# A change to a kernel

A Trainium2 kernel in Tile for eight cores. Each change is traced through the code before it is run; then its result is given, and at the end why.

## The inputs

From the reference program:

~~~python
kernel_name = 'mk_xattn_ffn_d2_seqx_r4_84fccd'
~~~

The reference program's inputs, by name, type and shape, before any split over the cores:

~~~text
x: bfloat16 [16, 128, 512]
ctx_512: bfloat16 [16, 128, 128]
L0_xattn_Wq: bfloat16 [512, 512]
L0_xattn_Wkv_expand: bfloat16 [1024, 128]
L0_xattn_Wout: bfloat16 [512, 512]
L0_ffn_Wg: bfloat16 [8, 512]
L0_ffn_W1: bfloat16 [8, 256, 512]
L0_ffn_W2: bfloat16 [8, 512, 256]
L0_ffn_W3: bfloat16 [8, 256, 512]
L0_ffn_bias: bfloat16 [8]
L1_ffn_gate_w: bfloat16 [2816, 512]
L1_ffn_down_w: bfloat16 [512, 1408]
L1_ffn_gate_norm_w: bfloat16 [512]
L1_ffn_down_norm_w: bfloat16 [1408]
~~~

## The kernel

This version passes the check below.

~~~python
from concourse import mybir
import concourse.bass as bass
from concourse.masks import make_identity
DT = mybir.dt
AF = mybir.ActivationFunctionType
ALU = mybir.AluOpType
AX = mybir.AxisListType
BF = DT.bfloat16
F32 = DT.float32
ALL = ("core_a", "core_b", "hbm")
GROUPS = [list(range(8))]
EPS = 1e-5
NEG = -1.0e30
MAGIC = 12582912.0
def input_shard_spec():
    return {
        "x": (ALL, None, None),
        "ctx_512": (ALL, None, None),
        "L1_ffn_gate_w": (ALL, None),
        "L1_ffn_down_w": (ALL, None),
    }
class Task:
    def __init__(self, gen, prio, ready):
        self.gen, self.prio, self.ready = gen, prio, ready
        self.done = None
        self.req = self.got = None
        self.eng, self.end = None, 0
class Order:
    LAT = 200
    LAT_SAME = 130
    TICK = 3413
    HANDICAP = {"dve": 700}
    T_WARM = 3000
    def __init__(self, banks):
        self.free = {}
        self.banks = {i: 0 for i in range(banks)}
        self.tasks = []
        self.cur = None
        self.cols = {}
        self.warm = None
    def spawn(self, gen, prio):
        t = Task(gen, prio, self.cur.ready + self.LAT if self.cur else 0)
        self.tasks.append(t)
        prev, self.cur = self.cur, t
        self._next(t)
        self.cur = prev
        return t
    def rel(self, *banks):
        for i in banks:
            self.banks[i] = self.cur.ready + self.LAT
    def _next(self, t):
        try:
            got, t.got = t.got, None
            t.req = t.gen.send(got)
        except StopIteration:
            t.done = t.ready + self.LAT
            self.tasks.remove(t)
    def start(self, t):
        k, v = t.req[:2]
        if k == "join":
            return max(t.ready, v.done) if v.done is not None else None
        if k == "until":
            return max(t.ready, v)
        lat = 0 if t.eng is None else self.LAT_SAME if k == t.eng else self.LAT
        st = max(t.ready, t.end + lat, self.free.get(k, 0))
        if len(t.req) > 2:
            n = t.req[2]
            return max(st, sorted(self.banks.values())[n - 1]) if len(self.banks) >= n else None
        return st
    def pick(self, *options):
        return min(options, key=lambda o: max(self.cur.ready + self.LAT, self.free.get(o[0], 0)) + o[1] + self.HANDICAP.get(o[0], 0))
    def pe_time(self, st, cols):
        i = int(st // self.TICK)
        self.cols[i] = self.cols.get(i, 0) + cols
        return cols * (0.53 if self.cols.get(i - 1, 0) > 3060 else 0.84)
    def keep_warm(self, st):
        t = max(self.free.get("pe", 0), self.T_WARM)
        while t + 500 < st:
            t += self.pe_time(t, 512)
            self.warm()
    def run(self):
        while self.tasks:
            best = None
            for t in self.tasks:
                st = self.start(t)
                if st is None:
                    continue
                key = (st + 60 * t.prio, t.prio)
                if best is None or key < best[0]:
                    best = (key, st, t)
            assert best is not None, "no chain can go on"
            _, st, t = best
            k, v = t.req[:2]
            if len(t.req) > 2:
                t.got = sorted(self.banks, key=self.banks.get)[:t.req[2]]
                for i in t.got:
                    del self.banks[i]
            if k in ("join", "until"):
                t.ready = st
            else:
                if k == "pe":
                    if self.warm:
                        self.keep_warm(st)
                    v = self.pe_time(st, v)
                self.free[k] = st + v
                t.eng, t.end = k, st + v
                t.ready = st + v
            self.cur = t
            self._next(t)
        self.cur = None
def kernel(tc, ins, outs):
    with (
        tc.sbuf_pool(name="const", bufs=1) as cp,
        tc.psum_pool(name="ps", bufs=1) as ps,
        tc.manual_schedule(),
    ):
        emit(tc, ins, outs, cp, ps)
def emit(tc, ins, outs, cp, ps):
    nc = tc.nc
    out = outs[0]
    od = Order(7)
    exps = set()
    def sb(shape, dt, name, tag=None, bufs=1):
        return cp.tile(shape, dt, name=name, tag=tag or name, bufs=bufs)
    x_all = sb([128, 2, 512], BF, "x_all")
    ctx_all = sb([128, 2, 128], BF, "ctx_all")
    wg_n = sb([8, 512], BF, "wg_n")
    bias_b = sb([128, 8], BF, "bias_b")
    gn_b = sb([128, 512], BF, "gn_b")
    dn_b = sb([128, 1408], BF, "dn_b")
    early = sb([128, 6144], BF, "early", tag="G0")
    wqT = early[:, 0:2048].rearrange("p (a f) -> p a f", a=4)
    woT = early[:, 2048:4096].rearrange("p (a f) -> p a f", a=4)
    wkvT = early[:, 4096:5120]
    kT = early[:, 5120:6144].rearrange("p (a f) -> p a f", a=4)
    ctxT = sb([128, 256], BF, "ctxT")
    gT = sb([128, 4, 352], BF, "gT")
    dT = sb([128, 11, 64], BF, "dT")
    junk = sb([128, 1408], BF, "junk", tag="hgn0")
    ld, ldt, ld2 = nc.sync.dma_start, nc.sync.dma_start_transpose, nc.scalar.dma_start
    ld(out=x_all[:], in_=ins["x"].rearrange("b s f -> s b f"))
    ldt(out=wqT, in_=ins["L0_xattn_Wq"][:, :])
    ldt(out=ctxT[:], in_=ins["ctx_512"].rearrange("b s l -> (b s) l"))
    ldt(out=wkvT, in_=ins["L0_xattn_Wkv_expand"][:, :])
    ld2(out=ctx_all[:], in_=ins["ctx_512"].rearrange("b s l -> s b l"))
    ldt(out=woT, in_=ins["L0_xattn_Wout"][:, :])
    ld2(out=wg_n[:], in_=ins["L0_ffn_Wg"][:, :])
    ld2(out=bias_b[:], in_=ins["L0_ffn_bias"][:].unsqueeze(0).broadcast_to([128, 8]))
    T_X, T_WQ, T_WKV, T_WO, T_WG = 3000, 5000, 6400, 8500, 5000
    T_L0 = 7900
    ident = sb([128, 128], BF, "ident")
    make_identity(nc, ident[:])
    ones_f = sb([128, 128], F32, "ones_f")
    nc.vector.memset(ones_f[:], 1.0)
    ab = sb([128, 2], F32, "ab")
    nc.vector.memset(ab[:], 0.0)
    mhalf = sb([128, 2], F32, "mhalf")
    nc.vector.memset(mhalf[:], -0.5)
    mask_qk = sb([128, 128], BF, "mask_qk")
    mask_kq = sb([128, 128], BF, "mask_kq")
    iota8 = sb([128, 2, 8], F32, "iota8")
    biasp = sb([128, 8], F32, "biasp")
    sel8 = sb([128, 8], F32, "sel8")
    sel = sb([128, 8, 128], BF, "sel")
    sel_e = sb([8, 8, 128], BF, "sel_e")
    nm0 = [[sb([128, 128], BF, f"nm0_{b}{u}") for u in range(2)] for b in range(2)]
    nm1 = [[sb([128, 128], BF, f"nm1_{b}{u}") for u in range(4)] for b in range(2)]
    v0 = [sb([128, 16, 33], BF, f"v0_{b}") for b in range(2)]
    v1 = [sb([128, 8, 17], BF, f"v1_{b}") for b in range(2)]
    cpad = [sb([128, 2, 4, 2, 2, 2, 16], BF, f"cpad{b}", tag=f"hg{b}") for b in range(2)]
    def const_early():
        yield ("pool", 400)
        nc.gpsimd.memset(mask_qk[:], 0.0)
        nc.gpsimd.affine_select(out=mask_qk[:], in_=mask_qk[:], compare_op=ALU.is_ge, fill=NEG,
                                base=0, pattern=[[-1, 128]], channel_multiplier=1)
        yield ("dve", 1300)
        nc.vector.tensor_reduce(sel8[:], ident[:].rearrange("p (j s) -> p s j", j=4)[:, 0:8, :], axis=AX.X, op=ALU.add)
        nc.vector.tensor_copy(sel[:], sel8[:].unsqueeze(2).broadcast_to([128, 8, 128]))
        nc.vector.tensor_copy(sel_e[:], ident[0:8, 0:8].unsqueeze(2).broadcast_to([8, 8, 128]))
        yield ("dve", 800)
        for b in range(2):
            for t in nm0[b]:
                nc.vector.memset(t[:].bitcast(F32), 0.0)
            nc.vector.memset(v0[b][:, :, 32:33], 1.0)
    def const_late():
        yield ("pool", 400)
        nc.gpsimd.memset(mask_kq[:], 0.0)
        nc.gpsimd.affine_select(out=mask_kq[:], in_=mask_kq[:], compare_op=ALU.is_ge, fill=NEG,
                                base=0, pattern=[[1, 128]], channel_multiplier=-1)
        yield ("pool", 240)
        for i in range(8):
            nc.gpsimd.memset(iota8[:, :, i:i + 1], float(i))
        for b in range(2):
            yield ("pool", 600)
            for t in nm1[b]:
                nc.gpsimd.memset(t[:], 0.0)
            nc.gpsimd.memset(v1[b][:, :, 16:17], 1.0)
            yield ("pool", 900)
            nc.gpsimd.memset(cpad[b][:], 0.0)
        yield ("until", 8000)
        for b in range(2):
            yield ("pool", 230)
            nc.gpsimd.tensor_copy(v1[b][:, :, 0:16], ctx_all[:, b, :].rearrange("p (h d) -> p h d", h=8))
            for i in range(2):
                for jj in range(2):
                    yield ("pool", 230)
                    nc.gpsimd.tensor_copy(cpad[b][:, i, :, :, jj, i, :],
                                          ctx_all[:, b, :].rearrange("p (c a d) -> p c a d", c=4, a=2))
    def bank(i, shape=(128, 512), dt=F32):
        return ps.tile(list(shape), dt, name=f"bk{i}", tag=f"bk{i}", bufs=1)
    warm_bank = bank(7)
    def warm():
        nc.tensor.matmul(warm_bank[:], ident[:], sel[:, 0:4, :], start=True, stop=True)
    od.warm = warm
    def evac(eng, dst, src):
        (nc.scalar.copy if eng == "act" else nc.vector.tensor_copy)(dst, src)
    def transp(dst_fn, src_fn, n, rows, eng="act"):
        for i0 in range(0, n, 4):
            m = min(4, n - i0)
            (k,) = yield ("pe", 128 * m, 1)
            t = bank(k, (128, 4, 128), BF)
            for i in range(m):
                nc.tensor.transpose(t[:, i, 0:rows], src_fn(i0 + i), ident[0:rows, 0:rows])
            yield (eng, 480 if eng == "act" else 331)
            evac(eng, dst_fn(i0, m), t[:, 0:m, 0:rows])
            od.rel(k)
    wgT = sb([128, 4, 8], BF, "wgT")
    def prep_kv():
        yield ("until", T_WKV)
        for m in range(0, 4, 2):
            (kb,) = yield ("pe", 512, 1)
            t = bank(kb)
            for i in range(2):
                nc.tensor.matmul(t[:, i * 256:(i + 1) * 256], wkvT[:, (m + i) * 128:(m + i + 1) * 128], ctxT[:], start=True, stop=True)
            yield ("act", 480)
            nc.scalar.copy(kT[:, m:m + 2, :], t[:].rearrange("p (a t) -> p a t", a=2))
            od.rel(kb)
        for b in range(2):
            od.spawn(prep_v(b), 1 + b)
    def prep_v(b):
        (kb,) = yield ("pe", 512, 1)
        t = bank(kb)
        nc.tensor.matmul(t[:], ctxT[:, b * 128:(b + 1) * 128], wkvT[:, 512:1024], start=True, stop=True)
        yield ("act", 480)
        nc.scalar.copy(v0[b][:, :, 0:32], t[:].rearrange("p (h d) -> p h d", h=16))
        od.rel(kb)
    def prep_wg():
        yield ("until", T_WG)
        (kb,) = yield ("pe", 100, 1)
        t = bank(kb, (128, 4, 8), BF)
        for c in range(4):
            nc.tensor.transpose(t[:, c, :], wg_n[:, c * 128:(c + 1) * 128], ident[0:8, 0:8])
        yield ("act", 80)
        nc.scalar.copy(wgT[:], t[:])
        od.rel(kb)
        yield ("pool", 80)
        nc.gpsimd.tensor_scalar(biasp[:], bias_b[:], 0.5, None, ALU.add)
    KP = [sb([128, 4, 2, 128], BF, f"KP{b}") for b in range(2)]
    def prep_l1():
        yield ("join", t_late)
        for b in range(2):
            cview = cpad[b][:].rearrange("p i c a jj ii d -> p i c (a jj ii d)")
            for i in range(2):
                (kb,) = yield ("pe", 512, 1)
                t = bank(kb, (128, 4, 128), BF)
                for c in range(4):
                    nc.tensor.transpose(t[:, c, :], cview[:, i, c, :], ident[:])
                yield ("act", 480)
                nc.scalar.activation(KP[b][:, :, i, :], t[:], AF.Copy, scale=0.25)
                od.rel(kb)
    gq = sb([128, 2, 4, 176], BF, "gq")
    dq = sb([128, 11, 64], BF, "dq")
    wmean = sb([128, 2], F32, "wmean")
    wscale = sb([128, 2], F32, "wscale")
    mysum = sb([128, 2], F32, "mysum")
    allsum = sb([128, 8, 2], F32, "allsum")
    gall, dall = [], []
    def quant_sums():
        yield ("until", T_D)
        yield ("act", 1400)
        nc.scalar.activation(junk[:], gT[:].rearrange("p a b -> p (a b)"), AF.Abs, accum_out=ab[:, 0:1])
        yield ("dve", 750)
        nc.vector.tensor_reduce(ab[:, 1:2], dT[:].rearrange("p a b -> p (a b)"), axis=AX.X, op=ALU.add, apply_absolute_value=True)
        (kb,) = yield ("pe", 30, 1)
        t = bank(kb)
        nc.tensor.matmul(t[:, 0:2], ones_f[:], ab[:], start=True, stop=True)
        yield ("dve", 70)
        nc.vector.tensor_copy(mysum[:], t[:, 0:2])
        od.rel(kb)
        yield ("pool", 1000)
        with tc.collective(replica_groups=GROUPS, shared_outs=[allsum[:]], sems=1) as cc:
            inc = cc.remote_dma_broadcast_einops(allsum[:], mysum[:], remote_sem=cc.sems[0], repeat="R p f -> S p R f")
            cc.wait_inc(cc.sems[0], inc, acquire=[allsum[:]])
    def quant_weights():
        yield ("join", t_sums)
        yield ("until", T_D + 7500)
        yield ("dve", 300)
        nc.vector.tensor_reduce(wmean[:], allsum[:].rearrange("p r f -> p f r"), axis=AX.X, op=ALU.add)
        nc.vector.tensor_scalar(wmean[:, 0:1], wmean[:, 0:1], 1.0 / (2816 * 512), 1e-5, ALU.mult, ALU.max)
        nc.vector.tensor_scalar(wmean[:, 1:2], wmean[:, 1:2], 1.0 / (1408 * 512), 1e-5, ALU.mult, ALU.max)
        nc.vector.reciprocal(wscale[:], wmean[:])
        for (d, src, i, n) in ((gq[:], gT[:].rearrange("p c (h n) -> p h c n", h=2), 0, 430), (dq[:], dT[:], 1, 250)):
            yield ("dve", n)
            nc.vector.tensor_scalar(d, src, wscale[:, i:i + 1], 192.0, ALU.mult, ALU.add)
            yield ("dve", n)
            nc.vector.tensor_scalar(d, d, 192.0, -1.0, ALU.subtract, ALU.max)
            yield ("dve", n)
            nc.vector.tensor_scalar(d, d, 1.0, None, ALU.min)
    def gather_weights():
        yield ("join", t_quant)
        yield ("pool", 200)
        gall.extend(sb([128, 8, 4, 176], BF, f"gall{h}", tag=f"G{h}") for h in range(2))
        dall.append(sb([128, 8, 11, 64], BF, "dall"))
        v = [g[:].rearrange("p r c n -> p r (c n)") for g in gall] + [dall[0][:].rearrange("p r c n -> p r (c n)")]
        src = [gq[:, h].rearrange("p c n -> p (c n)") for h in range(2)] + [dq[:].rearrange("p c n -> p (c n)")]
        with tc.collective(replica_groups=GROUPS, shared_outs=v, sems=3) as cc:
            incs = [cc.remote_dma_broadcast_einops(v[i], src[i], remote_sem=cc.sems[i], repeat="R p f -> S p R f") for i in range(3)]
            for i in range(3):
                cc.wait_inc(cc.sems[i], incs[i], acquire=[v[i]])
    EG = ((0,), (1,), (2, 3), (4, 5), (6, 7))
    w1T, w3T, w2T, T_E = {}, {}, {}, {}
    def load_moe():
        t0 = T_L0
        for g in EG:
            n, e0 = len(g), g[0]
            a = sb([128, 4, 256 * n], BF, f"w1T{e0}")
            ldt(out=a[:], in_=ins["L0_ffn_W1"][e0:e0 + n].rearrange("e f h -> (e f) h"))
            c = sb([128, 4, 256 * n], BF, f"w3T{e0}")
            ldt(out=c[:], in_=ins["L0_ffn_W3"][e0:e0 + n].rearrange("e f h -> (e f) h"))
            d = sb([128, 2, 512 * n], BF, f"w2T{e0}")
            ldt(out=d[:], in_=ins["L0_ffn_W2"][e0:e0 + n].rearrange("e f h -> (e f) h"))
            t0 += 3 * (896 * n + 280)
            for i, e in enumerate(g):
                w1T[e] = a[:, :, i * 256:(i + 1) * 256]
                w3T[e] = c[:, :, i * 256:(i + 1) * 256]
                w2T[e] = d[:, :, i * 512:(i + 1) * 512]
                T_E[e] = t0 + 900
    load_moe()
    ldt(out=gT[:], in_=ins["L1_ffn_gate_w"][:, :])
    ldt(out=dT[:], in_=ins["L1_ffn_down_w"][:, :])
    ld(out=gn_b[:], in_=ins["L1_ffn_gate_norm_w"][:].unsqueeze(0).broadcast_to([128, 512]))
    ld(out=dn_b[:], in_=ins["L1_ffn_down_norm_w"][:].unsqueeze(0).broadcast_to([128, 1408]))
    T_D = T_E[7] + 2600
    def sm(b, shape, name, dt=F32, bufs=2):
        return sb(shape, dt, f"{name}{b}", bufs=bufs)
    def ln_stats(b, xt):
        st = sm(b, [128, 6], "bnst")
        yield ("dve", 600)
        nc.vector.bn_stats(st[:], xt)
        mv = sm(b, [128, 2], "bnmv")
        yield ("dve", 75)
        nc.vector.bn_aggr(mv[:], st[:])
        return mv
    def layernorm(b, xt, src=None, after=None):
        mv = yield from ln_stats(b, xt if src is None else src)
        r = sm(b, [128, 2], "rstd")
        yield ("dve", 70)
        nc.vector.tensor_scalar(r[:, 1:2], mv[:, 1:2], EPS, None, ALU.add)
        yield ("pool", 510)
        nc.gpsimd.tensor_tensor(r[:, 0:1], r[:, 1:2], mhalf[:, 0:1], ALU.pow)
        if after:
            yield ("join", after)
        xn = sb([128, 512], BF, f"xn{b}")
        yield ("dve", 400)
        nc.vector.tensor_scalar(xn[:], xt, mv[:, 0:1], r[:, 0:1], ALU.subtract, ALU.mult)
        return xn
    def xT_of(b, xn, name, eng="act"):
        xnT = sb([128, 4, 128], BF, f"{name}{b}")
        yield from transp(lambda i0, m: xnT[:], lambda i: xn[:, i * 128:(i + 1) * 128], 4, 128, eng)
        return xnT
    def maxima(js, nm, S, ks):
        for jj, j in enumerate(js):
            yield ("dve", 600)
            nc.vector.tensor_reduce(nm[:, 32 * j:32 * j + 4], S[jj][:].rearrange("p (m k) -> p m k", m=4), axis=AX.X, op=ALU.max, negate=True)
            if jj == 0:
                od.rel(ks[0])
    def max_T(b, u, nm, k, pr):
        mT = sb([128, 128], BF, f"mT{b}{u}")
        t = bank(k, (128, 128), BF)
        def out():
            yield ("act", 160)
            nc.scalar.copy(mT[:], t[:])
            od.rel(k)
        yield ("pe", 128)
        nc.tensor.transpose(t[:], nm[:], ident[:])
        return mT, od.spawn(out(), pr)
    def sub_max(u, js, S, mT):
        yield ("pe", 600)
        for s in range(4):
            for jj, j in enumerate(js):
                r = slice(32 * j, 32 * j + 32)
                nc.tensor.matmul(S[jj][:, s * 128:(s + 1) * 128], sel[r, s, :], mT[r, :], start=False, stop=(s == 3), skip_group_check=True)
    def unit0(b, u, qT, P, o, pr):
        kb = kT[:, :, b * 128:(b + 1) * 128]
        js = (2 * u, 2 * u + 1)
        nm = nm0[b][u]
        def scores(left, right, m, stop):
            ks = yield ("pe", 1500, 2)
            S = [bank(k) for k in ks]
            for t in S:
                nc.tensor.matmul(t[:].rearrange("p (a t) -> p a t", a=4), ident[:], m[:].unsqueeze(1).broadcast_to([128, 4, 128]),
                                 start=True, stop=False, skip_group_check=True)
            for m in range(4):
                for jj, j in enumerate(js):
                    r = slice(32 * j, 32 * j + 32)
                    nc.tensor.matmul(S[jj][:, m * 128:(m + 1) * 128], left[r, m, :], right[r, m, :], start=False, stop=stop and m == 3, skip_group_check=True)
            return ks, S
        ks, S = yield from scores(qT, kb, mask_qk, True)
        yield from maxima(js, nm, S, ks)
        mT, tm = yield from max_T(b, u, nm, ks[1], pr)
        ks, S = yield from scores(kb, qT, mask_kq, False)
        yield ("join", tm)
        yield from sub_max(u, js, S, mT)
        for jj in range(2):
            yield ("act", 480)
            nc.scalar.activation(P[:, u, jj].rearrange("p m q -> p (m q)"), S[jj][:], AF.Exp)
        od.rel(ks[1])
        t = bank(ks[0])
        tv = t[:, 0:264].rearrange("p (m j d) -> p m j d", m=4, j=2)
        yield ("pe", 350)
        for m in range(4):
            for jj, j in enumerate(js):
                nc.tensor.matmul(tv[:, m, jj, :], P[:, u, jj, m, :], v0[b][:, 4 * m + j, :], start=True, stop=True)
        rc = sm(b, [128, 4, 2], "rc0")
        yield ("dve", 120)
        nc.vector.reciprocal(rc[:], tv[:, :, :, 32])
        yield ("dve", 340)
        nc.vector.tensor_tensor(o[:].rearrange("p (m j d) -> p m j d", m=4, j=4)[:, :, 2 * u:2 * u + 2, :], tv[:, :, :, 0:32],
                                rc[:].unsqueeze(3).broadcast_to([128, 4, 2, 32]), ALU.mult)
        od.rel(ks[0])
    def unit1(b, u, xnT, P, o1, x2, x3, pr):
        hf, pp = u // 2, u % 2
        js = (2 * pp, 2 * pp + 1)
        nm = nm1[b][u]
        ks = yield ("pe", 800, 2)
        S = [bank(k) for k in ks]
        for c2 in range(2):
            for jj, j in enumerate(js):
                r = slice(32 * j, 32 * j + 32)
                nc.tensor.matmul(S[jj][:, c2 * 256:(c2 + 1) * 256], xnT[r, hf * 2 + c2, :], KP[b][r, hf * 2 + c2, :, :], start=True, stop=True)
        yield from maxima(js, nm, S, ks)
        mT, tm = yield from max_T(b, u, nm, ks[1], pr)
        ks = yield ("pe", 800, 2)
        S = [bank(k) for k in ks]
        for s in range(4):
            c, i = hf * 2 + s // 2, s % 2
            for jj, j in enumerate(js):
                r = slice(32 * j, 32 * j + 32)
                nc.tensor.matmul(S[jj][:, s * 128:(s + 1) * 128], KP[b][r, c, i, :], xnT[r, c, :], start=(s == 0), stop=False, skip_group_check=True)
        yield ("join", tm)
        yield from sub_max(u, js, S, mT)
        for jj in range(2):
            yield ("act", 480)
            nc.scalar.activation(P[:, u, jj].rearrange("p m q -> p (m q)"), S[jj][:], AF.Exp)
        od.rel(ks[1])
        t = bank(ks[0])
        tv = t[:, 0:136].rearrange("p (c j i d) -> p c j i d", c=2, j=2, i=2)
        yield ("pe", 350)
        for c2 in range(2):
            for jj, j in enumerate(js):
                for i in range(2):
                    h = (hf * 2 + c2) * 8 + 2 * j + i
                    nc.tensor.matmul(tv[:, c2, jj, i, :], P[:, u, jj, c2 * 2 + i, :], v1[b][:, h // 4, :], start=True, stop=True)
        rc = sm(b, [128, 2, 4], "rc1")
        tw = t[:, 0:136].rearrange("p (c w d) -> p c w d", c=2, w=4)
        yield ("dve", 120)
        nc.vector.reciprocal(rc[:], tw[:, :, :, 16])
        yield ("dve", 210)
        exps.discard((b, u))
        part = lambda a: a[:].rearrange("p (c w d) -> p c w d", c=4, w=8)[:, 2 * hf:2 * hf + 2, 4 * pp:4 * pp + 4, :]
        nc.vector.tensor_tensor(part(o1), tw[:, :, :, 0:16], rc[:].unsqueeze(3).broadcast_to([128, 2, 4, 16]), ALU.mult)
        od.rel(ks[0])
        eng, n = od.pick(("pool", 320), ("dve", 200))
        yield (eng, n)
        (nc.gpsimd if eng == "pool" else nc.vector).tensor_tensor(part(x3), part(o1), part(x2), ALU.add)
    def router(b, xnT, ewB, pr):
        (kb,) = yield ("pe", 100, 1)
        t = bank(kb)
        for c in range(4):
            nc.tensor.matmul(t[:, 0:8], xnT[:, c, :], wgT[:, c, :], start=(c == 0), stop=(c == 3))
        rw = sm(b, [128, 8], "rw")
        yield ("act", 70)
        nc.scalar.activation(rw[:], t[:, 0:8], AF.Tanh, scale=0.5)
        od.rel(kb)
        sc, m8, i8, w8, s = (sm(b, [128, 8], n, DT.uint32 if n == "i8" else F32) for n in ("sc", "m8", "i8", "rwa", "rws"))
        oh, w = (sm(b, [128, 2, 8], n) for n in ("oh", "rwb"))
        yield ("dve", 77)
        nc.vector.scalar_tensor_tensor(sc[:], rw[:], 0.5, biasp[:], ALU.mult, ALU.add)
        yield ("dve", 77)
        nc.vector.max(m8[:], sc[:])
        yield ("dve", 77)
        nc.vector.max_index(i8[:], m8[:], sc[:])
        yield ("dve", 77)
        nc.vector.tensor_scalar(rw[:], rw[:], 1.00000012, None, ALU.add)
        yield ("dve", 77)
        nc.vector.tensor_tensor(oh[:], iota8[:], i8[:, 0:2].unsqueeze(2).broadcast_to([128, 2, 8]), ALU.is_equal)
        yield ("dve", 77)
        nc.vector.tensor_tensor(w[:], oh[:], rw[:].unsqueeze(1).broadcast_to([128, 2, 8]), ALU.mult)
        yield ("dve", 160)
        nc.vector.tensor_reduce(s[:, 0:1], w[:].rearrange("p k e -> p (k e)"), axis=AX.X, op=ALU.add)
        nc.vector.tensor_tensor(w8[:], w[:, 0, :], w[:, 1, :], ALU.add)
        yield ("dve", 77)
        nc.vector.reciprocal(s[:, 1:2], s[:, 0:1])
        ew = sm(b, [128, 8], "ew", BF)
        yield ("dve", 133)
        nc.vector.tensor_scalar(ew[:], w8[:], s[:, 1:2], None, ALU.mult)
        (kb,) = yield ("pe", 128, 1)
        tb = bank(kb, (8, 128), BF)
        nc.tensor.transpose(tb[:], ew[:], ident[:])
        ewT = sm(b, [8, 128], "ewT", BF)
        yield ("act", 160)
        nc.scalar.copy(ewT[:], tb[:])
        od.rel(kb)
        for g in range(2):
            (k,) = yield ("pe", 512, 1)
            t = bank(k)
            for i in range(4):
                nc.tensor.matmul(t[:, i * 128:(i + 1) * 128], sel_e[:, g * 4 + i, :], ewT[:], start=True, stop=True)
            yield ("act", 480)
            nc.scalar.copy(ewB[:, g * 4:(g + 1) * 4, :], t[:].rearrange("p (a t) -> p a t", a=4))
            od.rel(k)
    def expert_tail(b, e, t, kb, ewB, macc, rt, prev):
        th = sb([128, 256], F32, f"th{b}", bufs=3)
        yield ("act", 270)
        nc.scalar.activation(th[:], t[:, 0:256], AF.Tanh, scale=0.5)
        h3 = sb([128, 256], BF, f"h3{b}", bufs=4)
        def half3():
            yield ("act", 270)
            nc.scalar.activation(h3[:], t[:, 256:512], AF.Copy, scale=0.5)
        t3 = od.spawn(half3(), b + 1.1)
        sl = sb([128, 256], BF, f"sl{b}", bufs=4)
        yield ("dve", 335)
        nc.vector.scalar_tensor_tensor(sl[:], th[:], 1.0, t[:, 0:256], ALU.add, ALU.mult)
        yield ("join", t3)
        od.rel(kb)
        yield ("join", rt)
        g = sb([128, 2, 128], BF, f"g{b}", bufs=3)
        gw = sb([128, 2, 128], BF, f"gw{b}", bufs=3)
        for o, i, w in ((g, h3[:].rearrange("p (f t) -> p f t", f=2), ewB[:, e, :].unsqueeze(1).broadcast_to([128, 2, 128])),
                        (gw, g[:], sl[:].rearrange("p (f t) -> p f t", f=2))):
            eng, n = od.pick(("pool", 620), ("dve", 200))
            yield (eng, n)
            (nc.gpsimd if eng == "pool" else nc.vector).tensor_tensor(o[:], i, w, ALU.mult)
        if prev is not None:
            yield ("join", prev)
        if e == 0:
            macc.extend((yield ("pe", 1024, 1)))
            macc.append(bank(macc[0]))
        else:
            yield ("pe", 1024)
        for f in range(2):
            nc.tensor.matmul(macc[1][:], gw[:, f, :], w2T[e][:, f, :], start=(e == 0 and f == 0), stop=(e == 7 and f == 1))
    def act_quant(b, m, r):
        mm = sm(b, [128, 1], "mm")
        yield ("dve", 130)
        nc.vector.tensor_scalar(mm[:], m, r, 1e-5, ALU.mult, ALU.max)
        s = sm(b, [128, 1], "qs")
        yield ("dve", 75)
        nc.vector.reciprocal(s[:], mm[:])
        yield ("dve", 130)
        nc.vector.tensor_scalar(s[:], s[:], r, 127.0, ALU.mult, ALU.mult)
        return mm, s
    def quant_part(b, dst, src, s, qf, o, n):
        eng, ns = od.pick(("act", n + 150), ("dve", n // 2 + 60))
        yield (eng, ns)
        if eng == "act":
            nc.scalar.activation(qf[:, o:o + n], src[:, o:o + n], AF.Copy, scale=s[:], bias=MAGIC)
        else:
            nc.vector.tensor_scalar(qf[:, o:o + n], src[:, o:o + n], s[:], MAGIC, ALU.mult, ALU.add)
        yield ("dve", n // 2 + 60)
        nc.vector.tensor_scalar(dst[:, o:o + n], qf[:, o:o + n], MAGIC, 127.0, ALU.subtract, ALU.min)
    def batch(b, pr):
        yield ("until", T_X)
        xn = yield from layernorm(b, x_all[:, b, :])
        xnT = yield from xT_of(b, xn, "xnT", "dve")
        yield ("until", T_WQ)
        (kb,) = yield ("pe", 2048, 1)
        t = bank(kb)
        for m in range(4):
            for c in range(4):
                nc.tensor.matmul(t[:, m * 128:(m + 1) * 128], wqT[:, c, m * 128:(m + 1) * 128], xnT[:, c, :], start=(c == 0), stop=(c == 3))
        qT = sb([128, 4, 128], BF, f"qT{b}")
        yield ("act", 480)
        nc.scalar.activation(qT[:], t[:].rearrange("p (a t) -> p a t", a=4), AF.Copy, scale=32.0 ** -0.5)
        od.rel(kb)
        yield ("join", t_kv)
        P = sb([128, 2, 2, 4, 128], BF, f"P0{b}", tag=f"big{b}")
        o = sb([128, 512], BF, f"o0{b}")
        us = [od.spawn(unit0(b, u, qT, P, o, pr + 0.1 * u), pr + 0.1 * u) for u in range(2)]
        for u in us:
            yield ("join", u)
        oT = yield from xT_of(b, o, "oT", "act")
        yield ("until", T_WO)
        (kb,) = yield ("pe", 2560, 1)
        t = bank(kb)
        nc.tensor.matmul(t[:], ident[:], x_all[:, b, :], start=True, stop=False)
        for c in range(4):
            nc.tensor.matmul(t[:], oT[:, c, :], woT[:, c, :], start=False, stop=(c == 3))
        x1 = sb([128, 512], F32, f"x1_{b}", tag=f"xa{b}")
        def keep():
            yield ("act", 480)
            nc.scalar.copy(x1[:], t[:])
            od.rel(kb)
        tx = od.spawn(keep(), pr)
        xn = yield from layernorm(b, x1[:], t[:], tx)
        xnT = yield from xT_of(b, xn, "moe_xT", "act")
        ewB = sb([128, 8, 128], BF, f"ewB{b}")
        yield ("join", t_wg)
        rt = od.spawn(router(b, xnT, ewB, pr), pr - 8)
        macc = []
        prev = None
        tails = []
        for e in range(8):
            yield ("until", T_E[e])
            (kb,) = yield ("pe", 2048, 1)
            t = bank(kb)
            for wi, wT in enumerate((w1T[e], w3T[e])):
                for f in range(2):
                    s = wi * 2 + f
                    for c in range(4):
                        nc.tensor.matmul(t[:, s * 128:(s + 1) * 128], wT[:, c, f * 128:(f + 1) * 128], xnT[:, c, :], start=(c == 0), stop=(c == 3))
            prev = od.spawn(expert_tail(b, e, t, kb, ewB, macc, rt, prev), pr)
            tails.append(prev)
        yield ("join", prev)
        x2 = sb([128, 512], F32, f"x2_{b}", tag=f"xb{b}")
        yield ("dve", 600)
        nc.vector.tensor_tensor(x2[:], macc[1][:], x1[:], ALU.add)
        od.rel(macc[0])
        xn = yield from layernorm(b, x2[:])
        xnT = yield from xT_of(b, xn, "xnT", "act")
        yield ("join", t_l1)
        P = sb([128, 4, 2, 4, 128], BF, f"P1{b}", tag=f"big{b}")
        o1 = sb([128, 512], F32, f"o1{b}")
        x3 = sb([128, 512], F32, f"x3_{b}", tag=f"xa{b}")
        us = [od.spawn(unit1(b, u, xnT, P, o1, x2, x3, pr + 0.1 * u), pr + 0.1 * u) for u in range(4)]
        for u in us:
            yield ("join", u)
        yield ("join", t_gather)
        mv = yield from ln_stats(b, x3[:])
        def factor():
            yield ("dve", 70)
            nc.vector.tensor_scalar(rr[:, 1:2], mv[:, 1:2], 1.0 + EPS, EPS * EPS, ALU.mult, ALU.add)
            yield ("pool", 510)
            nc.gpsimd.tensor_tensor(rr[:, 0:1], rr[:, 1:2], mhalf[:, 0:1], ALU.pow)
        rr = sm(b, [128, 2], "rr")
        tf = od.spawn(factor(), pr)
        xg = sb([128, 512], F32, f"xg{b}")
        yield ("dve", 600)
        nc.vector.scalar_tensor_tensor(xg[:], x3[:], mv[:, 0:1], gn_b[:], ALU.subtract, ALU.mult)
        m = sm(b, [128, 1], "mx")
        yield ("dve", 600)
        nc.vector.tensor_reduce(m[:], xg[:], axis=AX.X, op=ALU.max, apply_absolute_value=True)
        yield ("join", tf)
        mm, s = yield from act_quant(b, m[:], rr[:, 0:1])
        qf = sb([128, 1408], F32, f"qf{b}", tag=f"big{b}")
        q = sb([128, 512], BF, f"q{b}", tag=f"o0{b}")
        yield from quant_part(b, q, xg, s, qf, 0, 512)
        cg = sm(b, [128, 1], "cg")
        yield ("dve", 130)
        nc.vector.tensor_scalar(cg[:], mm[:], wmean[:, 0:1], 1.0 / 127.0, ALU.mult, ALU.mult)
        cgs = sm(b, [128, 2], "cgs")
        yield ("dve", 260)
        nc.vector.tensor_scalar(cgs[:, 0:1], cg[:], 0.5, None, ALU.mult)
        nc.vector.tensor_scalar(cgs[:, 1:2], cg[:], cg[:], 0.5, ALU.mult, ALU.mult)
        qT = yield from xT_of(b, q, "oT", "act")
        hg = sb([128, 1408], BF, f"hgx{b}", tag=f"hg{b}")
        hgn = sb([128, 1408], BF, f"hgn{b}")
        jk = sb([128, 352], BF, f"jk{b}")
        ss = sm(b, [128, 4], "ss4")
        mx4 = sm(b, [128, 4], "mx4")
        def seg(R4):
            c = slice(R4 * 352, R4 * 352 + 352)
            def square():
                yield ("act", 440)
                nc.scalar.activation(jk[:], hg[:, c], AF.Square, accum_out=ss[:, R4:R4 + 1])
            sq = od.spawn(square(), pr + 0.5)
            yield ("pool", 720)
            nc.gpsimd.tensor_tensor(hgn[:, c], hg[:, c], dn_b[:, c], ALU.mult)
            yield ("dve", 430)
            nc.vector.tensor_reduce(mx4[:, R4:R4 + 1], hgn[:, c], axis=AX.X, op=ALU.max, apply_absolute_value=True)
            yield ("join", sq)
        def chunk_tail(t, kb, R4, h):
            o = R4 * 352 + h * 176
            if not exps:
                sl = sb([128, 176], F32, f"fth{b}", tag=f"th{b}", bufs=3)
                yield ("act", 300)
                nc.scalar.activation(sl[:], t[:, 0:176], AF.Silu, scale=cg[:])
                yield ("dve", 315)
                nc.vector.scalar_tensor_tensor(hg[:, o:o + 176], t[:, 176:352], cg[:], sl[:], ALU.mult, ALU.mult)
            else:
                th = sb([128, 176], F32, f"fth{b}", tag=f"th{b}", bufs=3)
                yield ("act", 300)
                nc.scalar.activation(th[:], t[:, 0:176], AF.Tanh, scale=cgs[:, 0:1])
                h3 = sb([128, 176], F32, f"fh3{b}", tag=f"fh3{b}", bufs=3)
                def half3():
                    yield ("act", 300)
                    nc.scalar.activation(h3[:], t[:, 176:352], AF.Copy, scale=cgs[:, 1:2])
                t3 = od.spawn(half3(), b + 1.1)
                sl = sb([128, 176], F32, f"fsl{b}", tag=f"fsl{b}", bufs=3)
                yield ("dve", 250)
                nc.vector.scalar_tensor_tensor(sl[:], th[:], 1.0, t[:, 0:176], ALU.add, ALU.mult)
                yield ("join", t3)
                eng, n = od.pick(("pool", 420), ("dve", 230))
                yield (eng, n)
                (nc.gpsimd if eng == "pool" else nc.vector).tensor_tensor(hg[:, o:o + 176], sl[:], h3[:], ALU.mult)
            od.rel(kb)
            if h == 1:
                yield from seg(R4)
        tails = []
        for h in range(2):
            for R4 in range(4):
                if len(tails) >= 3:
                    yield ("join", tails[-3])
                (kb,) = yield ("pe", 1408, 1)
                t = bank(kb)
                for gi in range(2):
                    for c in range(4):
                        nc.tensor.matmul(t[:, gi * 176:(gi + 1) * 176], qT[:, c, :], gall[h][:, R4 + 4 * gi, c, :], start=(c == 0), stop=(c == 3))
                tails.append(od.spawn(chunk_tail(t, kb, R4, h), pr))
        for t in tails:
            yield ("join", t)
        hv = sm(b, [128, 4], "hv")
        rh = sm(b, [128, 1], "rh")
        def factor2():
            yield ("dve", 77)
            nc.vector.tensor_reduce(hv[:, 0:1], ss[:], axis=AX.X, op=ALU.add)
            yield ("dve", 73)
            nc.vector.tensor_scalar(hv[:, 1:2], hv[:, 0:1], 1.0 / 1408.0, EPS, ALU.mult, ALU.add)
            yield ("pool", 510)
            nc.gpsimd.tensor_tensor(rh[:], hv[:, 1:2], mhalf[:, 0:1], ALU.pow)
        tf = od.spawn(factor2(), pr)
        yield ("dve", 77)
        nc.vector.tensor_reduce(hv[:, 2:3], mx4[:], axis=AX.X, op=ALU.max)
        yield ("join", tf)
        mm2, s = yield from act_quant(b, hv[:, 2:3], rh[:])
        hq = sb([128, 1408], BF, f"hq{b}", tag=f"w2T{2 + 2 * b}")
        hqT = sb([128, 11, 128], BF, f"hqT{b}", tag=f"w1T{2 + 2 * b}")
        def qpart(o, n):
            yield from quant_part(b, hq, hgn, s, qf, o, n)
            k = o // 128
            yield from transp(lambda i0, m: hqT[:, k:k + m, :], lambda i: hq[:, (k + i) * 128:(k + i + 1) * 128], n // 128, 128, "act")
        ts = [od.spawn(qpart(o, n), pr + 0.01 * o / 512) for o, n in ((0, 512), (512, 512), (1024, 384))]
        cd = sm(b, [128, 1], "cd")
        yield ("dve", 130)
        nc.vector.tensor_scalar(cd[:], mm2[:], wmean[:, 1:2], 1.0 / 127.0, ALU.mult, ALU.mult)
        res = sb([128, 2, 256], BF, f"res{b}", tag=f"xn{b}")
        for q_ in ts:
            yield ("join", q_)
        every = sb([128, 2, 8, 256], BF, f"every{b}", tag=f"big{b}")
        for hf in range(2):
            (kb,) = yield ("pe", 256 * 11, 1)
            t = bank(kb)
            for c in range(11):
                nc.tensor.matmul(t[:, 0:256].rearrange("p (r n) -> p r n", r=4), hqT[:, c, :], dall[0][:, 4 * hf:4 * hf + 4, c, :], start=(c == 0), stop=(c == 10))
            od.spawn(finish(b, hf, t, kb, cd, x3, res, every), pr)
    def finish(b, hf, t, kb, cd, x3, res, every):
        c = slice(256 * hf, 256 * hf + 256)
        yield ("dve", 400)
        nc.vector.scalar_tensor_tensor(res[:, hf, :], t[:, 0:256], cd[:], x3[:, c], ALU.mult, ALU.add)
        od.rel(kb)
        yield ("pool", 1000)
        with tc.collective(replica_groups=GROUPS, shared_outs=[every[:, hf]], sems=1) as cc:
            inc = cc.remote_dma_broadcast_einops(every[:, hf], res[:, hf, :], remote_sem=cc.sems[0], repeat="R p f -> S p R f")
            cc.wait_inc(cc.sems[0], inc, acquire=[every[:, hf]])
        nc.sync.dma_start(out=out.rearrange("(r b) s f -> b s r f", b=2)[b][:, :, c], in_=every[:, hf])
    od.spawn(const_early(), 0.5)
    t_late = od.spawn(const_late(), 4)
    t_kv = od.spawn(prep_kv(), 1)
    t_wg = od.spawn(prep_wg(), 3)
    t_l1 = od.spawn(prep_l1(), 5)
    t_sums = od.spawn(quant_sums(), -5)
    t_quant = od.spawn(quant_weights(), -5)
    t_gather = od.spawn(gather_weights(), 0)
    exps.update((b, u) for b in range(2) for u in range(4))
    for b in range(2):
        od.spawn(batch(b, 1 + b), 1 + b)
    od.run()
~~~

## The check

Each version is built for the chip and then run in the instruction-level simulator with its race detector on. The run must end, and the outputs must be finite and agree with the reference within bounds. A version can fail by a data race, a semaphore race, a deadlock, NaN or inf, wrong values, a read of memory that it has not written, or a refusal by the build. The simulator fills memory that was never written with NaN and refuses most reads of bytes that still belong to an earlier tile. Tile gives a tile its slot at its first write; tiles of one tag take their slots in the order in which the code first writes them, while other ready work may be reordered; a deadlock over slots is found when the kernel is built. The race detector takes semaphore waits and drains, with what follows from them, as order. Queue order serves between TensorE's matmuls and transposes, except in the row-tile case below; on another engine it does not order a compute instruction's write after an earlier compute instruction's read, whatever the distance. It also counts as data races, when nothing orders them, two engines on one PSUM bank and 32-partition quadrant, reads included; two matmuls from different row tiles of one tiling mode into one bank and quadrant; and two Pool instructions in which different Q7 cores both read or both write the same 16 partitions, the cores being counted from each operand's start partition. A wait on an engine's compute instruction covers its earlier compute instructions. Most reads of SBUF or PSUM bytes last written under another tensor's name are refused, padding included.

## Change 1, to the kernel above

~~~diff
--- before.py
+++ after.py
@@ -29,7 +29,9 @@
     LAT = 200
     LAT_SAME = 130
     TICK = 3413
-    HANDICAP = {"dve": 700}
+    WEIGHT = 30
+    YIELD = 0.0
+    HANDICAP = {"dve": 250}
     T_WARM = 3000
     def __init__(self, banks):
         self.free = {}
@@ -80,16 +82,15 @@
             self.warm()
     def run(self):
         while self.tasks:
-            best = None
-            for t in self.tasks:
-                st = self.start(t)
-                if st is None:
-                    continue
-                key = (st + 60 * t.prio, t.prio)
-                if best is None or key < best[0]:
-                    best = (key, st, t)
-            assert best is not None, "no chain can go on"
-            _, st, t = best
+            ready = [(st + self.WEIGHT * t.prio, t.prio, i, st) for i, t in enumerate(self.tasks) if (st := self.start(t)) is not None]
+            assert ready, "no chain can go on"
+            _, prio, i, st = min(ready)
+            k, v = self.tasks[i].req[:2]
+            if k in ("pe", "act", "dve", "pool"):
+                rivals = [r for r in ready if self.tasks[r[2]].req[0] == k and r[1] < prio and r[3] < st + self.YIELD * v]
+                if rivals:
+                    _, prio, i, st = min(rivals, key=lambda r: (r[1], r[3]))
+            t = self.tasks[i]
             k, v = t.req[:2]
             if len(t.req) > 2:
                 t.got = sorted(self.banks, key=self.banks.get)[:t.req[2]]
@@ -385,7 +386,7 @@
         nc.tensor.transpose(t[:], nm[:], ident[:])
         return mT, od.spawn(out(), pr)
     def sub_max(u, js, S, mT):
-        yield ("pe", 600)
+        yield ("pe", 720)
         for s in range(4):
             for jj, j in enumerate(js):
                 r = slice(32 * j, 32 * j + 32)
@@ -395,7 +396,7 @@
         js = (2 * u, 2 * u + 1)
         nm = nm0[b][u]
         def scores(left, right, m, stop):
-            ks = yield ("pe", 1500, 2)
+            ks = yield ("pe", 1740, 2)
             S = [bank(k) for k in ks]
             for t in S:
                 nc.tensor.matmul(t[:].rearrange("p (a t) -> p a t", a=4), ident[:], m[:].unsqueeze(1).broadcast_to([128, 4, 128]),
@@ -417,7 +418,7 @@
         od.rel(ks[1])
         t = bank(ks[0])
         tv = t[:, 0:264].rearrange("p (m j d) -> p m j d", m=4, j=2)
-        yield ("pe", 350)
+        yield ("pe", 520)
         for m in range(4):
             for jj, j in enumerate(js):
                 nc.tensor.matmul(tv[:, m, jj, :], P[:, u, jj, m, :], v0[b][:, 4 * m + j, :], start=True, stop=True)
@@ -455,7 +456,7 @@
         od.rel(ks[1])
         t = bank(ks[0])
         tv = t[:, 0:136].rearrange("p (c j i d) -> p c j i d", c=2, j=2, i=2)
-        yield ("pe", 350)
+        yield ("pe", 520)
         for c2 in range(2):
             for jj, j in enumerate(js):
                 for i in range(2):
@@ -523,12 +524,12 @@
         th = sb([128, 256], F32, f"th{b}", bufs=3)
         yield ("act", 270)
         nc.scalar.activation(th[:], t[:, 0:256], AF.Tanh, scale=0.5)
-        h3 = sb([128, 256], BF, f"h3{b}", bufs=4)
+        h3 = sb([128, 256], BF, f"h3{b}", bufs=6)
         def half3():
             yield ("act", 270)
             nc.scalar.activation(h3[:], t[:, 256:512], AF.Copy, scale=0.5)
         t3 = od.spawn(half3(), b + 1.1)
-        sl = sb([128, 256], BF, f"sl{b}", bufs=4)
+        sl = sb([128, 256], BF, f"sl{b}", bufs=6)
         yield ("dve", 335)
         nc.vector.scalar_tensor_tensor(sl[:], th[:], 1.0, t[:, 0:256], ALU.add, ALU.mult)
         yield ("join", t3)
@@ -612,6 +613,8 @@
         tails = []
         for e in range(8):
             yield ("until", T_E[e])
+            if e >= 6:
+                yield ("join", tails[e - 6])
             (kb,) = yield ("pe", 2048, 1)
             t = bank(kb)
             for wi, wT in enumerate((w1T[e], w3T[e])):
@@ -633,10 +636,16 @@
         o1 = sb([128, 512], F32, f"o1{b}")
         x3 = sb([128, 512], F32, f"x3_{b}", tag=f"xa{b}")
         us = [od.spawn(unit1(b, u, xnT, P, o1, x2, x3, pr + 0.1 * u), pr + 0.1 * u) for u in range(4)]
+        st = sm(b, [128, 2, 6], "bnst2")
         for u in us:
             yield ("join", u)
-        yield ("join", t_gather)
-        mv = yield from ln_stats(b, x3[:])
+            if u is us[1] or u is us[3]:
+                hf = 0 if u is us[1] else 1
+                yield ("dve", 335)
+                nc.vector.bn_stats(st[:, hf, :], x3[:, 256 * hf:256 * hf + 256])
+        mv = sm(b, [128, 2], "bnmv")
+        yield ("dve", 75)
+        nc.vector.bn_aggr(mv[:], st[:])
         def factor():
             yield ("dve", 70)
             nc.vector.tensor_scalar(rr[:, 1:2], mv[:, 1:2], 1.0 + EPS, EPS * EPS, ALU.mult, ALU.add)
@@ -674,8 +683,9 @@
                 yield ("act", 440)
                 nc.scalar.activation(jk[:], hg[:, c], AF.Square, accum_out=ss[:, R4:R4 + 1])
             sq = od.spawn(square(), pr + 0.5)
-            yield ("pool", 720)
-            nc.gpsimd.tensor_tensor(hgn[:, c], hg[:, c], dn_b[:, c], ALU.mult)
+            eng, n = od.pick(("pool", 810), ("dve", 250))
+            yield (eng, n)
+            (nc.gpsimd if eng == "pool" else nc.vector).tensor_tensor(hgn[:, c], hg[:, c], dn_b[:, c], ALU.mult)
             yield ("dve", 430)
             nc.vector.tensor_reduce(mx4[:, R4:R4 + 1], hgn[:, c], axis=AX.X, op=ALU.max, apply_absolute_value=True)
             yield ("join", sq)
@@ -707,8 +717,9 @@
             if h == 1:
                 yield from seg(R4)
         tails = []
-        for h in range(2):
-            for R4 in range(4):
+        yield ("join", t_gather)
+        for R4 in range(4):
+            for h in range(2):
                 if len(tails) >= 3:
                     yield ("join", tails[-3])
                 (kb,) = yield ("pe", 1408, 1)
@@ -744,14 +755,18 @@
         yield ("dve", 130)
         nc.vector.tensor_scalar(cd[:], mm2[:], wmean[:, 1:2], 1.0 / 127.0, ALU.mult, ALU.mult)
         res = sb([128, 2, 256], BF, f"res{b}", tag=f"xn{b}")
-        for q_ in ts:
-            yield ("join", q_)
         every = sb([128, 2, 8, 256], BF, f"every{b}", tag=f"big{b}")
         for hf in range(2):
-            (kb,) = yield ("pe", 256 * 11, 1)
-            t = bank(kb)
-            for c in range(11):
-                nc.tensor.matmul(t[:, 0:256].rearrange("p (r n) -> p r n", r=4), hqT[:, c, :], dall[0][:, 4 * hf:4 * hf + 4, c, :], start=(c == 0), stop=(c == 10))
+            for i in range(3):
+                yield ("join", ts[i])
+                cs = range(4 * i, min(4 * i + 4, 11))
+                if i == 0:
+                    (kb,) = yield ("pe", 256 * len(cs), 1)
+                    t = bank(kb)
+                else:
+                    yield ("pe", 256 * len(cs))
+                for c in cs:
+                    nc.tensor.matmul(t[:, 0:256].rearrange("p (r n) -> p r n", r=4), hqT[:, c, :], dall[0][:, 4 * hf:4 * hf + 4, c, :], start=(c == 0), stop=(c == 10))
             od.spawn(finish(b, hf, t, kb, cd, x3, res, every), pr)
     def finish(b, hf, t, kb, cd, x3, res, every):
         c = slice(256 * hf, 256 * hf + 256)
~~~

### Trace

1. Hunks in order.
 - `Order`: `WEIGHT = 30`, `YIELD = 0.0`, DVE handicap 250.
 - `run`: a new choice rule with `rivals`.
 - `sub_max`, `scores` and both P·V steps: only modelled PE times.
 - `expert_tail`: tags `h3{b}` and `sl{b}` go from 4 to 6 slots.
 - Expert loop: `join tails[e - 6]` from e=6.
 - Last norm: new tile `bnst2{b}` [128,2,6], two `bn_stats` on halves of `x3`, one `bn_aggr`; `join t_gather` leaves this place.
 - `seg`: the `hgn` product may run on DVE.
 - Chunk loop: R4 outside, h inside, with `join t_gather` before it.
 - Down projection: the 11 matmuls split 4, 4, 3, each part after `ts[i]`.

2. Choice rule. Can it take a request without a start time? `ready` holds only tasks whose `start` is not None, and `rivals` is drawn from `ready`, so a rival asking for banks has them. `_, prio, i, st` and `t = self.tasks[i]` are set before use. With YIELD 0 a rival needs a lower prio and a strictly earlier start. Equal keys fall to the lower task index, so older tasks of one prio go first. The rule is sound; the emission order changes, so hand-kept orders need checking.

3. Expert slots. `h3` and `sl` are written before `yield ("join", rt)` and read after it. Experts 0 to 5 fill slots 0 to 5. At e=6 the batch joins `tails[0]`, whose `gw` product (last reader of `sl`) and `g` product (reader of `h3`) are then emitted; e=7 joins `tails[1]`. So the seventh write meets a tile whose readers are already in the stream. Does the join block a bank the router needs? The batch holds no `kb` while joining: each tail runs `od.rel(kb)` before `join rt`. No cycle there.

4. `g` and `gw` keep 3 slots while up to six tails leave `join rt` together. Can g3 be emitted on DVE before gw0? Suppose all choose DVE at time 0: g0 takes 0–200, gw0 may start at 330, g1 takes 200–400, then gw0 and g2 both start at 400 and gw0 has the lower index. At most two `g` precede gw0. gw3 waits for the first expert's matmuls on PE; these need gw0 and one bank, and queued PE work ahead of them uses banks whose readers were emitted before `rel`, except that `keep` does not wait for the `bn_stats` on the Wout bank before its `rel`. No loop is seen.

5. Space. The growth is 2 slots × 512 B × 2 tags × 2 batches = 4096 B, plus `bnst2` at 48 B, padded 64 B, × 4 = 256 B. The old total in padded bytes:
 - x_all through dn_b 7456; G0 12288, G1 11264, dall 11264; ctxT, gT, dT 4736; hgn0 and hgn1 5632.
 - Constants, masks, nm and v tiles 11328; hg 5632; wgT and KP 4160; gq, dq and sums 4384.
 - Expert weights 49152; xn, xnT, moe_xT, oT, qT 10240; mT 2048; big 16384; o0 2048; xa, xb, o1, ewB 16384; ewT 1024.
 - th 6144, h3 and sl 8192, g and gw 6144, xg 4096, jk 1408, fh3 and fsl 8448, small tiles 3456.
 The sum is 213312 B. The new sum is 217664 B, about 212.6 KiB. The Trainium skill's SBUF page gives 224 KiB active and about 208 KiB (212992 B) after the descriptor scratch. The passing version, padded, already stands 320 B above that figure, so the effective limit is either higher or the padding is smaller; unpadded, the old total lies near 212000 B and the new one above 212992. The printed lines do not fix the limit; this remains a real risk of refusal, not a finding.

6. Last norm. Does `bn_stats` on `x3[:, 0:256]` run after its writers? `us` is joined in order; at `us[1]` units 0 and 1 are done. For u=0,1, hf=0 and `part` takes c 0–1, w 0–3 then 4–7: columns 0 to 255 exactly. Units 2 and 3 write 256 to 511. Both halves hold 256 elements, and `bn_aggr` reads all 12 values. `hf` and `st` are new locals of `batch`; no nested function there reads them from it.

7. Moved `join t_gather`. `cg` reads `wmean[:, 0:1]` before the new join. Is `wmean` written by then? Times: T_E[7] = 7900 + 3·(896·8 + 280·5) + 900 = 34504, T_D = 37104, so `quant_weights` wakes at 44604 with prio −5. A batch reaches `cg` only after experts 6 and 7 (both ready at 34504; four expert steps of about 1.6 µs on PE for two batches), a norm, four attention units and a second norm. Eight units spend about 1.2 µs of DVE each on maxima alone, twice 600, so `cg` falls past 52000. The write comes first by several microseconds. `cd` is later still, and `gall` and `dall` are read after the join.

8. Chunk order. `seg(R4)` runs in the h=1 tail and reads `hg[:, c]`, 352 columns, half of them written by the h=0 tail, now its immediate predecessor, with no join between. Can h=1 overtake? The h=1 tail begins one chunk later, 1408 columns, about 746 ns. On the Silu path both write on DVE, equal prio, older index first. On the Tanh path the older tail may choose Pool: th ends 300, sl near 750, Pool starts near 950, against the younger tail's DVE write near 1250 and a `square` another 200 later. Overtaking needs Pool held a further microsecond after the choice, while `exps` is non-empty, which concerns only batch 0. Possible in form, improbable by these numbers.

9. `seg` on DVE: `hgn`, `hg`, `dn_b` are SBUF bf16 tiles starting at partition 0; legal. `hgn0` shares its tag with `junk`, whose last access is in `quant_sums`, earlier.

10. Down projection. `join ts[0]` covers hqT 0–3, `ts[1]` 4–7, `ts[2]` 8–10. `start` is only c=0, `stop` only c=10. The bank from hf=0 stays out of the free set until `finish`, so qpart transposes use others. The Trainium skill's PSUM page says `first_mm` clears bits across its own bank only, so other banks' starts do not disturb this partial sum. `every` shares `big{b}` with `qf`; the first `finish` is spawned after all three joins, so `qf` has its readers emitted. No early remote write is requested.

11. Weighing. No certain fault appears. The riskiest new access is `seg`'s read of the h=0 half of `hg`, closed by the 746 ns lead and the older-index rule; next is the 4352 B growth against an unprinted limit. The forecast is a pass with moderate doubt.

Verdict before the run: it passes the check (chance of passing: 69 in 100).

### Result

The version passed the check.

## Why change 1 passed

A near version deadlocked:

~~~text
concourse.bass_interp.DeadlockException: Deadlock detected!
Tile sl0_793 (needed by I-813, InstTensorScalarPtr from kernel.py::534) is waiting for a slot of tag 'sl0' (without tag= or offset=, a tile's tag is its name) of pool 'const' (bufs=4); all of that tag's slots are held by sl0_690, sl0_719, sl0_751, sl0_764.
If the tiles on a line above must be live at the same time, raise bufs= for their tag or give some of them another tag.
Core 0, ins I-814, InstActivation from kernel.py::530 deadlocked waiting for instruction I-813, InstTensorScalarPtr from kernel.py::534 to complete in instruction I-814
[cut]
~~~

From that version to this one (the hunks that bear on the fault; 4 others are left out):

~~~diff
--- before.py
+++ after.py
@@ -525,10 +525,10 @@
         yield ("act", 270)
         nc.scalar.activation(th[:], t[:, 0:256], AF.Tanh, scale=0.5)
-        h3 = sb([128, 256], BF, f"h3{b}", bufs=4)
+        h3 = sb([128, 256], BF, f"h3{b}", bufs=6)
         def half3():
             yield ("act", 270)
             nc.scalar.activation(h3[:], t[:, 256:512], AF.Copy, scale=0.5)
         t3 = od.spawn(half3(), b + 1.1)
-        sl = sb([128, 256], BF, f"sl{b}", bufs=4)
+        sl = sb([128, 256], BF, f"sl{b}", bufs=6)
         yield ("dve", 335)
         nc.vector.scalar_tensor_tensor(sl[:], th[:], 1.0, t[:, 0:256], ALU.add, ALU.mult)
@@ -614,4 +614,6 @@
         for e in range(8):
             yield ("until", T_E[e])
+            if e >= 6:
+                yield ("join", tails[e - 6])
             (kb,) = yield ("pe", 2048, 1)
             t = bank(kb)
~~~

The place most easily broken is `expert_tail`. It writes `sl` and `h3` before `yield ("join", rt)`, and their readers, the `g` and `gw` products, are emitted after it. While the router is late, each further expert holds another slot of both tags.

The near version had `bufs=4` and no join in the expert loop. Its message shows the result: `sl0_793`, needed by I-813 (the `scalar_tensor_tensor` into `sl`), waits for a slot while four earlier `sl0` tiles hold all of them. I-814, an activation, then waits for I-813. Likely the work that would free a slot, the holders' `gw` products or the router before them, stood later in the engines' order; the cut message does not show the rest of the cycle.

Two edits close this. `bufs=6` holds experts 0 to 5. For e=6 and e=7, `yield ("join", tails[e - 6])` lets the batch go on only when tail 0 or tail 1 has ended, so the last readers of the oldest tiles are already emitted before the seventh and eighth writes. The rule, inferred from the message and the code, is that a write reusing a slot is safe when it is emitted after the old tile's last reader. The wait itself blocks no router bank: each tail runs `od.rel(kb)` before joining `rt`.

The trace in hindsight. The forecast was right; step 3 decided it, with the slots and the join. Step 11 ranked the chunk order and the space above it.
Step 6 calls `hf` a new local of `batch`, but the down projection's `for hf in range(2)` already bound it there; nothing breaks by it.
Step 7 argues "Eight units spend about 1.2 µs of DVE each"; batch 0 joins only its own four `us` before `cg`, so its maxima sum to 4.8 µs and the margin after 44604 is smaller and estimated.
Step 8, "Pool starts near 950", omits `yield ("join", t3)`: `half3` runs 500 to 800 and is done at 1000. Its "near 1250" for the younger write fits only a tail on the Silu path; on the Tanh path that tail joins its own `half3` near 1746.
Step 5 recounts to 213312 and 217664 B; its limit was not printed. The build accepted the size, although the skill page gives about 208 KiB. The pass settles the doubts of steps 4, 5, 7 and 8 for this build and simulation, not for the chip.

To carry over. When a chain writes slotted tiles before a join and reads them after it, count how many chains can wait there against `bufs`, and check that some join places the oldest tile's last reader before the write that reuses its slot.
